# A change to a kernel

A Trainium2 kernel in raw Bass. Each change is traced through the code before it is run; then its result is given, and at the end why.

## The inputs

The reference program's inputs, by name, type and shape:

~~~text
L0_attn_x: float32 [2, 1024, 128]
L0_attn_ln_l_g: float32 [128]
L0_attn_ln_l_b: float32 [128]
L0_attn_ln_g_g: float32 [128]
L0_attn_ln_g_b: float32 [128]
L0_attn_wl_in: float32 [384, 128]
L0_attn_bl_in: float32 [384]
L0_attn_wl_out: float32 [128, 128]
L0_attn_bl_out: float32 [128]
L0_attn_wg_in: float32 [384, 128]
L0_attn_bg_in: float32 [384]
L0_attn_wg_out: float32 [128, 128]
L0_attn_bg_out: float32 [128]
L0_ffn_index_b: int32 [256]
L0_ffn_index_t: int32 [256]
L0_ffn_sw1: float32 [64, 128]
L0_ffn_sb1: float32 [64]
L0_ffn_sw2: float32 [64, 128]
L0_ffn_sb2: float32 [64]
L0_ffn_sw3: float32 [128, 64]
L0_ffn_sb3: float32 [128]
L0_ffn_s_ln_g: float32 [64]
L0_ffn_s_ln_b: float32 [64]
L0_ffn_sg_w: float32 [1, 128]
L0_ffn_sg_b: float32 [1]
L0_ffn_eg_w: float32 [8, 128]
L0_ffn_eg_b: float32 [8]
L0_ffn_exp_bias: float32 [8]
L0_ffn_ew1: float32 [8, 64, 128]
L0_ffn_eb1: float32 [8, 64]
L0_ffn_ew2: float32 [8, 64, 128]
L0_ffn_eb2: float32 [8, 64]
L0_ffn_ew3: float32 [8, 128, 64]
L0_ffn_eb3: float32 [8, 128]
L0_ffn_sel_ln_g: float32 [64]
L0_ffn_sel_ln_b: float32 [64]
L1_attn_w_q: float32 [16, 64, 128]
L1_attn_w_k: float32 [16, 64, 128]
L1_attn_w_v: float32 [16, 64, 128]
L1_attn_w_o: float32 [128, 1024]
L1_ffn_gate_w: float32 [128, 8]
L1_ffn_w1: float32 [8, 128, 512]
L1_ffn_b1: float32 [8, 512]
L1_ffn_w2: float32 [8, 512, 128]
L1_ffn_b2: float32 [8, 128]
L2_attn_ln_w: float32 [2, 128]
L2_attn_ln_b: float32 [2, 128]
L2_attn_Wk: float32 [2, 128, 128]
L2_attn_Wv: float32 [2, 128, 128]
L2_attn_Wr: float32 [2, 128, 128]
L2_attn_Wo: float32 [2, 128, 128]
L2_ffn_wg1: float32 [128, 32]
L2_ffn_bg1: float32 [32]
L2_ffn_wg2: float32 [32, 8]
L2_ffn_w_in: float32 [8, 128, 256]
L2_ffn_w_out: float32 [8, 256, 128]
L3_attn_Wq: float32 [16, 128, 8]
L3_attn_Wk: float32 [16, 128, 8]
L3_attn_Wv: float32 [16, 128, 8]
L3_attn_gn_weight: float32 [128]
L3_attn_gn_bias: float32 [128]
L3_attn_Wout: float32 [128, 128]
L3_ffn_Wg: float32 [128, 8]
L3_ffn_W1: float32 [8, 128, 256]
L3_ffn_b1: float32 [8, 256]
L3_ffn_W2: float32 [8, 256, 128]
L3_ffn_b2: float32 [8, 128]
~~~

## The kernel

This version passes the check below. Parts that the changes do not touch are left out, as marked.

~~~python
from contextlib import ExitStack
import concourse.bass as bass
from concourse import mybir
F32 = mybir.dt.float32
I32 = mybir.dt.int32
BF16 = mybir.dt.bfloat16
ALU = mybir.AluOpType
ACT = mybir.ActivationFunctionType
AX = mybir.AxisListType
P = 128
D = 128
B = 2
T = 1024
NT = B * T // P
TB = T // P
GT = 4
NG = NT // GT
GW = GT * P
NE = 8
EPS = 1e-5
class Steps:
    def __init__(self, eng, sem):
        self.eng, self.sem, self.base, self.k, self.turn, self.per = eng, sem, 0, 0, None, 0
    def done(self, ins):
        ins.then_inc(self.sem, 1)
        self.k += 1
        at = self.base + self.k
        self.eng.wait_ge(self.sem, at if self.turn is None else self.turn * self.per + at)
    def loop(self, turn, per, first=0):
        self.base, self.k, self.turn, self.per = self.base + self.k - first * per, 0, turn, per
    def end(self, end):
        assert self.k == self.per, (self.k, self.per)
        self.base, self.k, self.turn = self.base + self.per * end, 0, None
class Core:
    def __init__(self, nc, ctx):
        self.nc, self.ctx, self.shared = nc, ctx, {}
        self.x = self.sb("x", [P, NT, D])
        self.xn = self.sb("xn", [P, NT, D])
        self.xnT = self.sb("xnT", [P, NT * P])
        self.acc = self.sb("acc", [P, NT, D])
        self.ident = self.sb("ident", [P, P])
        self.stat = self.sb("stat", [P, NT, 6])
        self.small = self.sb("small", [P, 24, NT])
        self.ps = ctx.enter_context(nc.psum_tensor("ps", [P, 8, 512], F32))
# ... lines 45 to 50 left out
        self.arena = self.sb("arena", [P, 19840])
# ... lines 52 to 54 left out
        self.ident_bf = self.sb("ident_bf", [P, P], BF16)
        self.zeros = self.sb("zeros", [P, GW], BF16)
        self.future = self.sb("future", [P, P], BF16)
# ... lines 58 to 62 left out
        sem, start = self.shared[name]
        self.shared[name][1] += total
        return Signal(sem, start)
    def ahead(self, name):
        return Signal(self.sem(name), 1)
    def sem(self, name):
        return self.ctx.enter_context(self.nc.semaphore(name))
def carve(area, *shapes):
    at, out = 0, []
    for shape in shapes:
        n = 1
        for s in shape:
            n *= s
        v = area[:, at:at + n]
        if len(shape) == 2:
            v = v.rearrange("p (a b) -> p a b", b=shape[1])
        elif len(shape) == 3:
            v = v.rearrange("p (a b c) -> p a b c", b=shape[1], c=shape[2])
        out.append(v)
        at += n
    assert at <= area.shape[1], at
    return out
# ... lines 85 to 87 left out
    for _ in range(3):
# ... lines 89 to 91 left out
def row_stats(dve, st, src, stat, n, width, sm, inner=False):
    for i in range(n):
        last = dve.bn_stats(stat[:, i, :], src[:, i, :])
# ... lines 95 to 116 left out
        self.sem, self.start = sem, start
    def at(self, n):
        return self.start + n
class Norm:
    def __init__(self, k, n):
        self.rows = k.counted("rows_normed", NG)
        self.turned = k.counted("turned", NG)
        self.ready = k.counted("xT_ready", NG)
def norm_vector(dve, st, k, s, inner=False, src=None, dst=None):
    src = k.x if src is None else src
    dst = k.xn if dst is None else dst
    mean, rstd = row_stats(dve, st, src, k.stat, NT, D, k.small, inner)
    for t in range(NT):
        ins = dve.tensor_scalar(dst[:, t, :], src[:, t, :], mean[:, t:t + 1], rstd[:, t:t + 1],
                                ALU.subtract, ALU.mult)
        if s is not None and t % GT == GT - 1:
            ins.then_inc(s.rows.sem, 1)
    if s is None:
        st.done(ins)
def norm_tensor(pe, k, s):
    for g in range(NG):
        pe.wait_ge(s.rows.sem, s.rows.at(g + 1))
# ... lines 139 to 143 left out
def norm_scalar(act, k, s, scale=None, bias=None):
    for g in range(NG):
        act.wait_ge(s.turned.sem, s.turned.at(g + 1))
        dst, src = k.xnT[:, g * GW:(g + 1) * GW], k.ps[:, 6 + g % 2, :]
# ... lines 148 to 167 left out
        self.y_mm = k.counted("moe_y_mm", NG * NE * nf)
        self.y_used = k.counted("moe_y_used", NG * NE)
def moe_tensor(pe, k, s):
# ... lines 171 to 180 left out
    for t in range(NT):
        cols = slice(t * P, (t + 1) * P)
        lhs, rhs = (w.glowT[:, cols], w.wg2[:, :]) if s.gate == "gelu" else (k.xnT[:, cols], w.gate[:, :])
        ins = pe.matmul(k.ps[:, 4, t * NE:(t + 1) * NE], lhs, rhs, start=True, stop=True)
# ... lines 185 to 199 left out
    nf, S = s.nf, NE * s.nf
    with pe.Fori(0, NG) as g:
        def hidden(i):
            pe.wait_ge(s.hidden.sem, s.hidden.at(g * S + i + 1))
            e, f = divmod(i, nf)
            pe.matmul(k.ps[:, i % 2, :], w.w1[:, e, f * P:(f + 1) * P], k.xnT[:, bass.ts(g, GW)],
                      start=True, stop=True).then_inc(s.hidden_mm.sem, 1)
        hidden(0)
        for i in range(S):
            if i + 1 < S:
                hidden(i + 1)
            e, f = divmod(i, nf)
            pe.wait_ge(s.hidden.sem, s.hidden.at(g * S + i + 3))
            if f == 0:
                pe.wait_ge(s.y_used.sem, s.y_used.at(g * NE + e + 1))
            for j in range(GT):
                ins = pe.matmul(k.ps[:, 2 + e % 2, j * P:(j + 1) * P], w.h[:, i % 2, j * P:(j + 1) * P],
                                w.w2[:, e, f, :], start=(f == 0 and j == 0), stop=(f == nf - 1),
                                skip_group_check=True)
            ins.then_inc(s.y_mm.sem, 1)
def moe_scalar(act, k, s):
    w = s.w
    act.wait_ge(w.loaded, w.loads)
    if s.hidden.start == 0:
        act.sem_inc(s.hidden.sem, 2)
    norm_scalar(act, k, s.norm)
    if s.gate == "gelu":
        for g in range(NG):
            act.wait_ge(s.glow.sem, s.glow.at(g + 1))
            act.activation(w.glowT[:, g * GW:(g + 1) * GW], k.ps[0:32, g, :], ACT.Gelu,
                           bias=w.bg1[:, :]).then_inc(s.glow_ready.sem, 1)
    act.wait_ge(s.gap.sem, s.gap.at(1))
    act.activation(k.route[:, 5], k.route[:, 4], ACT.Exp).then_inc(s.ratio.sem, 1)
    if w.b2 is not None:
        for g in range(NG):
            act.wait_ge(s.combT_ps.sem, s.combT_ps.at(g + 1))
            act.activation(k.combT[:, g * GW:(g + 1) * GW], k.ps[0:NE, g, :], ACT.Copy).then_inc(s.combT.sem, 1)
    S = NE * s.nf
    with act.Fori(0, NG) as g:
        for i in range(S):
            act.wait_ge(s.hidden_mm.sem, s.hidden_mm.at(g * S + i + 1))
            act.wait_ge(s.y_mm.sem, s.y_mm.at(g * S + i + 1))
            kw = {} if w.b1 is None else {"bias": w.b1[:, i:i + 1]}
            act.activation(w.h[:, i % 2, :], k.ps[:, i % 2, :], s.func, **kw).then_inc(s.hidden.sem, 1)
def moe_vector(dve, st, k, s):
    w = s.w
    if s.y_mm.start == 0:
        dve.sem_inc(s.y_mm.sem, 2)
        dve.sem_inc(s.y_used.sem, 2)
# ... lines 249 to 255 left out
    def top(src, m, mask):
        st.done(dve.tensor_reduce(m, src, AX.X, ALU.max))
        st.done(dve.tensor_tensor(R[:, 3], src, wide(m), ALU.is_equal))
        st.done(dve.scalar_tensor_tensor(R[:, 3], R[:, 3], -float(NE), k.iota8[:, :, :], ALU.mult, ALU.add))
        st.done(dve.tensor_reduce(i1, R[:, 3], AX.X, ALU.min))
# ... lines 261 to 264 left out
    st.done(dve.scalar_tensor_tensor(R[:, 0], R[:, 1], -3.0e38, R[:, 0], ALU.mult, ALU.add))
    top(R[:, 0], m2, R[:, 2])
    st.done(dve.tensor_tensor(R[:, 1], R[:, 1], R[:, 2], ALU.add))
    dve.wait_ge(s.ratio.sem, s.ratio.at(1))
    st.done(dve.tensor_tensor(R[:, 2], R[:, 5], R[:, 1], ALU.mult))
    st.done(dve.tensor_reduce(tot, R[:, 5] if s.gate == "gelu" else R[:, 2], AX.X, ALU.add))
    st.done(dve.reciprocal(tot, tot))
    dve.tensor_tensor(k.comb[:, :, :], R[:, 2], wide(tot), ALU.mult).then_inc(s.routed.sem, 1)
    if w.b2 is not None:
        for g in range(NG):
            dve.wait_ge(s.bias_ps.sem, s.bias_ps.at(g + 1))
            ins = dve.tensor_copy(k.acc[:, g * GT:(g + 1) * GT, :],
                                  k.ps[:, 4 + g, :].rearrange("p (j d) -> p j d", d=D))
    else:
        ins = dve.memset(k.acc[:, :, :], 0.0)
    st.done(ins)
    S = NE * s.nf
    with dve.Fori(0, NG) as g:
        for e in range(NE):
            dve.wait_ge(s.y_mm.sem, s.y_mm.at(g * S + (e + 1) * s.nf + 2))
            dve.wait_ge(s.y_used.sem, s.y_used.at(g * NE + e + 2))
            for j in range(GT):
                acc = k.acc[:, bass.ds(g * GT + j, 1), :]
                ins = dve.scalar_tensor_tensor(acc, k.ps[:, 2 + e % 2:3 + e % 2, j * P:(j + 1) * P],
                                               k.comb[:, bass.ds(g * GT + j, 1), e], acc,
                                               ALU.mult, ALU.add)
            ins.then_inc(s.y_used.sem, 1)
    dve.wait_ge(s.y_used.sem, s.y_used.at(NG * NE + 2))
    st.done(dve.scalar_tensor_tensor(k.x[:, :, :], k.acc[:, :, :], 0.5, k.x[:, :, :], ALU.mult, ALU.add))
# ... lines 294 to 502 stand in the diff
    def __init__(self, k, n, w):
        self.norm = Norm(k, n)
        self.w = w
        self.norms = [self.norm, Norm(k, f"{n}b")]
        self.kvr = k.sem(f"{n}_kvr")
        self.k_out = k.sem(f"{n}_k_out")
        self.kv = k.sem(f"{n}_kv")
        self.y = k.sem(f"{n}_y")
        self.o_mm = k.sem(f"{n}_o_mm")
        self.o_used = k.sem(f"{n}_o_used")
        self.h, self.kk, self.r, self.states, self.prod, self.decay = carve(
            k.arena, (NT, D), (NT * P,), (NT * P,), (NT * P,), (NT * P,), (T,))
def mix_tensor(pe, k, s):
    w = s.w
    pe.wait_ge(w.loaded, w.loads)
    for i in range(s.LAYERS):
        norm_tensor(pe, k, s.norms[i])
        for g in range(NG):
            n = i * NG + g
            pe.wait_ge(s.norms[i].ready.sem, s.norms[i].ready.at(g + 1))
            if n >= 2:
                pe.wait_ge(s.kv, n - 1)
                pe.wait_ge(s.k_out, n - 1)
            for c in range(3):
                ins = pe.matmul(k.ps[:, 3 * (g % 2) + c, :], w.kvr[:, i, c, :], k.xnT[:, g * GW:(g + 1) * GW],
                                start=True, stop=True)
            ins.then_inc(s.kvr, 1)
        for g in range(NG):
            n = i * NG + g
            pe.wait_ge(s.y, i * B + g // (NG // B) + 1)
            if n >= 2:
                pe.wait_ge(s.o_used, n - 1)
            for j in range(GT):
                t = g * GT + j
                ins = pe.matmul(k.ps[:, 6 + g % 2, j * P:(j + 1) * P], s.prod[:, t * P:(t + 1) * P],
                                w.wo[:, i, :], start=True, stop=True)
            ins.then_inc(s.o_mm, 1)
def mix_scalar(act, k, s):
    w = s.w
    act.wait_ge(w.loaded, w.loads)
    for i in range(s.LAYERS):
        norm_scalar(act, k, s.norms[i], scale=w.ln[:, 0, i:i + 1], bias=w.ln[:, 1, i:i + 1])
        for g in range(NG):
            act.wait_ge(s.kvr, i * NG + g + 1)
            if i:
                act.wait_ge(s.y, B)
            cols = slice(g * GW, (g + 1) * GW)
            act.activation(s.r[:, cols], k.ps[:, 3 * (g % 2) + 2, :], ACT.Sigmoid)
            act.activation(s.kk[:, cols], k.ps[:, 3 * (g % 2), :], ACT.Copy).then_inc(s.k_out, 1)
def mix_vector(dve, st, k, s):
    norm_vector(dve, st, k, None, dst=s.h)
    st.done(dve.memset(s.decay[:, :], s.DECAY))
    for i in range(s.LAYERS):
        norm_vector(dve, st, k, s.norms[i], src=s.h)
        for g in range(NG):
            n = i * NG + g
            dve.wait_ge(s.k_out, n + 1)
            cols = slice(g * GW, (g + 1) * GW)
            dve.scalar_tensor_tensor(s.kk[:, cols], s.kk[:, cols], 1.0 - s.DECAY, k.ps[:, 3 * (g % 2) + 1, :],
                                     ALU.mult, ALU.mult).then_inc(s.kv, 1)
            if g % (NG // B) == NG // B - 1:
                b = g // (NG // B)
                cols = slice(b * T, (b + 1) * T)
                dve.wait_ge(s.kv, n + 1)
                st.done(dve.tensor_tensor_scan(s.states[:, cols], s.decay[:, :], s.kk[:, cols], 0.0,
                                               ALU.mult, ALU.add))
                if i:
                    dve.wait_ge(s.o_mm, NG)
                dve.tensor_tensor(s.prod[:, cols], s.states[:, cols], s.r[:, cols], ALU.mult).then_inc(s.y, 1)
        for g in range(NG):
            n = i * NG + g
            dve.wait_ge(s.o_mm, n + 1)
# ... lines 575 to 579 left out
class Retention:
    HEADS, DH = 16, 8
    R = HEADS // 4
    def __init__(self, k, n, w):
        self.norm, self.w = Norm(k, n), w
        self.xl_ready = k.sem(f"{n}_xl")
        self.proj = k.sem(f"{n}_proj")
        self.q_plain = k.sem(f"{n}_q_plain")
        self.q_out = k.sem(f"{n}_q_out")
        self.kv_out = k.sem(f"{n}_kv_out")
        self.scores = k.sem(f"{n}_scores")
# ... lines 591 to 593 left out
        self.o_mm = k.ahead(f"{n}_o_mm")
        self.o_out = k.ahead(f"{n}_o_out")
# ... lines 596 to 598 left out
        self.y_mm = k.sem(f"{n}_y_mm")
        self.y_used = k.sem(f"{n}_y_used")
        (self.qm, self.oT, self.v, self.kd, self.S, self.KV, self.gs, self.gr) = carve(
            k.arena, (self.HEADS, GW), (self.R, NT * P), (GT, P), (GT, P), (self.R, P), (P,), (10, NT),
            (NT, 6))
        self.qT, self.kT, self.xl, self.qd = carve(k.xn.rearrange("p a b -> p (a b)"), (GW,), (GW,), (GW,), (GW,))
        self.pT = k.acc.rearrange("p t d -> p (t d)").rearrange("p (h l) -> p h l", l=P)
def retention_pool(pool, k, s):
    with pool.Fori(0, NG) as g:
        pool.wait_ge(s.norm.ready.sem, s.norm.ready.at(NG))
        pool.wait_ge(s.o_mm.sem, s.o_mm.at(GT * g))
        pool.tensor_copy(s.xl, k.xnT[:, bass.ts(g, GW)]).then_inc(s.xl_ready, 1)
def retention_tensor(pe, k, s):
    pe.sem_inc(s.o_mm.sem, 1)
# ... lines 613 to 616 left out
    with pe.Fori(0, NG) as g:
# ... lines 618 to 621 left out
        for bank, rhs in ((2, w.wk), (3, w.wv)):
# ... lines 623 to 625 left out
        ins.then_inc(s.proj, 1)
        def scores(c):
            for r in range(R):
                if c:
                    pe.wait_ge(s.decayed.sem, s.decayed.at((g * GT + c - 1) * R + r + 1))
                pe.matmul(k.ps[:, r, :], s.kT[:, c * P:(c + 1) * P], s.qm[:, 4 * r:4 * r + 4, c * P:(c + 1) * P],
                          start=True, stop=True).then_inc(s.scores, 1)
        pe.wait_ge(s.q_out, g + 1)
        pe.wait_ge(s.kv_out, g + 1)
        scores(0)
        for c in range(GT):
# ... lines 637 to 640 left out
            pe.wait_ge(s.o_out.sem, s.o_out.at(n))
# ... lines 642 to 646 left out
            for r in range(R):
                pe.wait_ge(s.decayed.sem, s.decayed.at(n * R + r + 1))
                for q in range(4):
                    h = 4 * r + q
                    ins = pe.matmul(k.ps[32 * q:32 * q + 8, 4, r * P:(r + 1) * P], s.v[:, c, 8 * h:8 * h + 8],
                                    s.pT[:, h, :], start=False, stop=True, tile_position=(0, 32 * q),
                                    skip_group_check=True)
            ins.then_inc(s.o_mm.sem, 1)
# ... lines 655 to 658 left out
    for g in range(NG):
        pe.wait_ge(s.normed, g // (NG // B) + 1)
        if g >= 2:
            pe.wait_ge(s.y_used, g - 1)
# ... lines 663 to 667 left out
        ins.then_inc(s.y_mm, 1)
def retention_scalar(act, k, s):
    act.sem_inc(s.o_out.sem, 1)
# ... lines 671 to 673 left out
    with act.Fori(0, NG) as g:
        act.wait_ge(s.proj, g + 1)
        act.activation(s.qT, k.ps[:, 0, :], ACT.Copy).then_inc(s.q_plain, 1)
# ... lines 677 to 679 left out
        ins.then_inc(s.q_out, 1)
        for c in range(GT):
            act.wait_ge(s.o_mm.sem, s.o_mm.at(g * GT + c + 1))
# ... lines 683 to 802 left out
        ins = pe.matmul(k.ps[0:NE, 1, 0:D], w.bsel[:, q, :], w.ew3[:, q, :], start=(q == 0), stop=(q == NE // 2 - 1))
# ... lines 804 to 831 left out
def l0moe_tensor(pe, k, s):
# ... lines 833 to 844 left out
        ins = pe.matmul(k.ps[:, 4, 0:s.M], k.xn[:, t, :], s.hot[:, t, :], start=(t == 0), stop=(t == NT - 1))
# ... lines 846 to 853 left out
        ins = pe.matmul(k.ps[:, 5, m * 9:m * 9 + 9], s.xmT[:, m * P:(m + 1) * P], w.score[:, :],
                        start=True, stop=True)
    ins.then_inc(s.m_mm.sem, 1)
    def turn(src, n):
        for q in range(2):
            for j in range(4):
                i = 4 * q + j
                ins = pe.transpose(k.ps[:, 6 + q, j * P:(j + 1) * P],
                                   src[:, 2 * i:2 * i + 2, :].rearrange("p a b -> p (a b)"), k.ident[:, :])
            ins.then_inc(s.zT_ps.sem, 1)
# ... lines 864 to 868 left out
    for q in range(2):
        for t in range(8 * q, 8 * q + 8):
            j = t % 8 // 2
            rows = slice(64 * (t % 2), 64 * (t % 2) + 64)
# ... lines 873 to 878 left out
        ins = pe.transpose(k.ps[0:NE, 4, m * P:(m + 1) * P], s.rt[:, 8 + m, 0:NE], k.ident[:, :])
# ... lines 880 to 886 left out
        ins = pe.matmul(k.ps[:, 5, m * P:(m + 1) * P], s.cT[0:NE, m * P:(m + 1) * P], w.B3[:, :],
                        start=False, stop=True)
# ... lines 889 to 920 left out
def l0moe_vector(dve, st, k, s):
# ... lines 922 to 971 left out
        ins = dve.tensor_tensor(z, z, R[:, 8 + m, 0:NE].unsqueeze(2).broadcast_to([P, NE, s.H]), ALU.mult)
# ... lines 973 to 984 left out
    cols = k.ps[:, :, :].rearrange("p a (b c) -> p a b c", c=256)
# ... lines 986 to 999 left out
        ins = dve.scalar_tensor_tensor(k.x[:, t, :], s.so[:, t, :], f[:, t:t + 1], k.x[:, t, :], ALU.mult, ALU.add)
    st.done(ins)
class Full:
    HEADS, DH = 16, 8
    ROWS = 9 * DH
    MAX_ROW = 96
    QH = T // GW
# ... lines 1007 to 1014 left out
        self.q_out = k.sem(f"{n}_q_out")
# ... lines 1016 to 1021 left out
        self.zeroed = k.sem(f"{n}_zeroed")
# ... lines 1023 to 1027 left out
        self.negmax = k.sem(f"{n}_negmax")
        self.max_parts = k.sem(f"{n}_max_parts")
        self.scores = k.sem(f"{n}_scores")
        self.probs = k.sem(f"{n}_probs")
        self.values = k.sem(f"{n}_values")
        self.o_out = k.sem(f"{n}_o_out")
# ... lines 1034 to 1038 left out
        self.y_mm = k.sem(f"{n}_y_mm")
        self.y_used = k.sem(f"{n}_y_used")
        self.biased = k.sem(f"{n}_biased")
        self.q32, self.k32, parts, stacks, self.loc, nm2, self.nm, self.sums, self.rsum, nmT, self.nmr = carve(
            k.arena, (NT * P,), (NT * P,), (2 * 3 * NT * P // 2,), (self.SLOTS * 2 * T // 2,), (20, 8),
            (2 * TB * self.QH,), (TB,), (TB, self.DH + 1), (TB,), (2 * 3 * P // 2,), (P,))
        self.nm2 = nm2.rearrange("p (a t h) -> p a t h", a=2, h=self.QH)
        self.pT, = carve(k.arena, (TB, T))
# ... lines 1047 to 1050 left out
        self.acc = k.acc
# ... lines 1052 to 1058 left out
        at = (4 if not alone else 0) if i is None else i + (i >= 4 and q != -2)
# ... lines 1060 to 1065 left out
def full_sync(sp, k, s):
# ... lines 1067 to 1074 left out
    def load(slot, head, b):
        sp.dma_start(s.stack[s.MAX_ROW:s.MAX_ROW + 3, slot, 0, :], s.stack[s.MAX_ROW + 3:s.MAX_ROW + 6, slot, 0, :])\
            .then_inc(s.stacked[slot], 16)
        for i in range(3):
            rows = s.stack[3 * i * s.DH:3 * (i + 1) * s.DH, slot, :, :]
# ... lines 1080 to 1088 left out
    def turn(t, last=False):
        for q in range(s.SLOTS):
            if not (last and q == s.SLOTS - 1):
                max_rows(t * s.SLOTS + (q + 1), (q + 1) % s.SLOTS)
            if not last:
                sp.wait_ge(s.scores, t * (s.SLOTS * TB) + (q + 1) * TB)
                load(q, (t + 1) * (s.SLOTS // B) + q // B, q % B)
# ... lines 1096 to 1101 left out
def full_pool(pool, k, s):
# ... lines 1103 to 1114 left out
    def turn(t, first=False):
        for q in range(s.SLOTS):
            if not (first and q < 2):
                pool.wait_ge(s.values, t * (s.SLOTS * TB // 2) + (q - 1) * (TB // 2))
            b = q % B
            pool.tensor_copy(s.vs[:, q % 2, :, 0:s.DH],
                             s.v[:, b * TB:(b + 1) * TB, bass.ds(t * (s.SLOTS // B * s.DH) + q // B * s.DH, s.DH)])\
                .then_inc(s.vg, 1)
    turn(0, first=True)
    with pool.Fori(1, s.TURNS) as t:
        turn(t)
def full_tensor(pe, k, s):
# ... lines 1127 to 1145 left out
        ins = pe.matmul(k.ps[:, 4, 4 * c:4 * c + 4], w.wl[:, c, :], s.xl, start=True, stop=True)
# ... lines 1147 to 1152 left out
    def by_query(t, q, i, slot, laps):
        _, bank, free = s.item(t, q, i)
        qt, half = divmod(i, s.QH)
# ... lines 1156 to 1161 left out
    def turn_max(t, q, n, alone=False):
        _, bank, free = s.item(t, q, None, alone)
# ... lines 1164 to 1175 left out
    def values(n, m, place, first=False):
        if m == 0:
            pe.wait_ge(s.vg, n + 1)
            if not first:
                pe.wait_ge(s.oT_used, n)
            pe.matmul(k.ps[:, 7, :], k.zeros[:, 0:P], k.zeros[:, :], start=True, stop=False, skip_group_check=True)
        pe.wait_ge(s.probs, n * TB + (2 * m + 2))
        for h in range(s.QH):
            for odd in range(2):
                at = 32 * (2 * h + odd)
                ins = pe.matmul(k.ps[at:at + s.DH + 1, 7, :], s.vs[:, place, 2 * m + odd, :],
                                s.pT[:, 2 * m + odd, h * GW:(h + 1) * GW], start=False, stop=(m == TB // 2 - 1),
                                tile_position=(0, at), skip_group_check=True)
        ins.then_inc(s.values, 1)
# ... lines 1190 to 1194 left out
    def turn(t, first=False, last=False):
        for q in range(s.SLOTS):
            n = t * s.SLOTS + q
            begin = first and q == 0
            more = not (last and q >= s.SLOTS - 2)
            for kt in range(TB):
                by_key(n, kt, q, t, begin)
                if more:
                    for i in range(2 * kt, 2 * kt + 2):
                        by_query(t, q, i, (q + 2) % s.SLOTS, t + (1 if q >= 2 else 0))
                if kt == 1 and not (last and q == s.SLOTS - 1):
                    turn_max(t, q, n + 1, alone=not more)
                if kt == 1 and not begin:
                    values(n - 1, 3, (q - 1) % 2)
                if kt == 3 and not begin:
                    by_token(n - 1)
                if kt in (4, 6, 7):
                    values(n, (4, 6, 7).index(kt), q % 2, first=begin)
# ... lines 1213 to 1218 left out
    turn(0, first=True)
# ... lines 1220 to 1230 left out
    for g in range(NG):
        pe.wait_ge(s.fT, g + 1)
        for j in range(GT):
            tile = g * GT + j
            first = tile % TB == 0
# ... lines 1236 to 1243 left out
def full_scalar(act, k, s):
    w = s.w
    act.wait_ge(w.loaded, w.loads)
    for g in range(NG):
        act.wait_ge(s.norm.turned.sem, s.norm.turned.at(g + 1))
        b = g // (NG // B)
        if g % (NG // B) == 0:
            ins = act.activation(s.xl[:, 2 * b:2 * b + 2], k.ps[:, 6 + g % 2, 0:2], ACT.Identity,
                                 bias=w.cols[:, 3:4], scale=w.cols[:, 2:3])
            if b == B - 1:
                ins.then_inc(s.local_act, 1)
        act.activation(k.xnT[:, g * GW:(g + 1) * GW], k.ps[:, 6 + g % 2, :], ACT.Identity,
                       bias=w.cols[:, 1:2], scale=w.cols[:, 0:1]).then_inc(s.norm.ready.sem, 1)
# ... lines 1257 to 1265 left out
        ins = act.activation(s.qkv[:, c, :], k.ps[:, 4, 4 * c:4 * c + 4], ACT.Identity,
                             bias=(w.scaled[:, 1:2], w.cols[:, 8:9], w.cols[:, 9:10])[c],
                             scale=(s.DH ** -0.5, 1.0, 1.0)[c])
# ... lines 1269 to 1271 left out
    def o_copy(n, first=False):
        act.wait_ge(s.values, n * (TB // 2) + TB // 2)
        if not first:
            act.wait_ge(s.oT_mm, n)
        act.activation(s.o, k.ps[:, 7, :], ACT.Copy).then_inc(s.o_out, 1)
    def turn(t, first=False):
        for q in range(s.SLOTS):
            n = t * s.SLOTS + q
            begin = first and q == 0
            for kt in range(TB):
                if kt == 3 and not begin:
                    o_copy(n - 1, first=first and q == 1)
                act.wait_ge(s.scores, n * TB + (kt + 1))
                if not begin:
                    act.wait_ge(s.values, n * (TB // 2) + (kt // 2 + 1 - TB // 2))
                bank = 3 + 2 * (kt % 2)
                act.activation(s.pT[:, kt, :], k.ps[:, bank:bank + 2, :].rearrange("p a b -> p (a b)"), ACT.Exp)\
                    .then_inc(s.probs, 1)
    turn(0, first=True)
# ... lines 1291 to 1302 left out
    norm_vector(dve, st, k, s.norm, inner=True)
    for c, src in enumerate((s.q32, s.k32)):
# ... lines 1305 to 1340 left out
        number, bank, _ = s.item(t, q, i)
        qt, half = divmod(i, s.QH)
# ... lines 1343 to 1351 left out
        number, bank, _ = s.item(t, q, None, alone)
# ... lines 1353 to 1363 left out
    def normalize(n, head, b, first=False):
# ... lines 1365 to 1374 left out
    def turn(t, first=False, last=False):
        for q in range(s.SLOTS):
            n = t * s.SLOTS + q
            begin = first and q == 0
            more = not (last and q >= s.SLOTS - 2)
            if not (last and q == s.SLOTS - 1):
                start, _, _ = s.item(t, q, 0)
                both_halves(start, start - 12, (q + 1) % 2)
            for kt in range(TB):
                if more:
                    piece(t, q, 2 * kt, q % 2)
                    piece(t, q, 2 * kt + 1, q % 2)
                if kt == 1 and not (last and q == s.SLOTS - 1):
                    if not begin:
                        if q == 0:
                            dve.wait_ge(s.stacked[s.SLOTS - 1], t * lap)
                        else:
                            dve.wait_ge(s.stacked[q - 1], t * lap + lap)
                    max_parts(t, q, n + 1, (q + 1) % 2, alone=not more)
                if kt == 4 and not begin:
                    normalize(n - 1, t * (s.SLOTS // B) + (q - 1) // B, (q - 1) % B, first=first and q == 1)
# ... lines 1396 to 1402 left out
    turn(0, first=True)
    per = 4 * 3
    with dve.Fori(1, s.TURNS - 1) as t:
        st.loop(t, per, first=1)
# ... lines 1407 to 1450 left out
        A1.wq, A1.wk, A1.wv, A1.wo = (k.sb(f"l1a_{m}", [P, Causal.HEADS * Causal.DH]) for m in ("wq", "wk", "wv", "wo"))
        A2 = Weights(k, "l2a")
        A2.kvr, A2.wo, A2.ln = k.sb("l2a_kvr", [P, 2, 3, D]), k.sb("l2a_wo", [P, 2, D]), k.sb("l2a_ln", [P, 2, 2])
# ... lines 1454 to 1461 left out
        F0.sw3, F0.ew3, F0.sb_rows, F0.bsel, F0.bmask, F0.ln, F0.tmp, F0.tmpc, ib, it, ibc, itc = carve(
            k.arena, (D,), (4, D), (P,), (4, NE), (4, NE), (4,), (256,), (2,), (256,), (256,), (2,), (2,))
        F0.ib, F0.it, F0.ibc, F0.itc = (v.bitcast(I32) for v in (ib, it, ibc, itc))
        F0.prep, F0.prep_mm = k.sem("l0_prep"), k.sem("l0_prep_mm")
        A0 = Weights(k, "l0a")
        A0.wg, A0.wl, A0.cols = k.sb("l0a_wg", [P, 4, P]), k.sb("l0a_wl", [P, 4, P]), k.sb("l0a_cols", [P, 10])
# ... lines 1468 to 1488 left out
        tiles = lambda a: a.rearrange("b (t p) d -> p (b t) d", p=P)
# ... lines 1490 to 1527 left out
        for w, _, _ in todo + late:
# ... lines 1529 to 1639 left out
    wq, wk, wv, wo = a["L1_attn_w_q"], a["L1_attn_w_k"], a["L1_attn_w_v"], a["L1_attn_w_o"]
# ... lines 1641 to 1717 left out
~~~

## The check

Each version is built for the chip and then run in the instruction-level simulator with its race detector on. The run must end, and the outputs must be finite and agree with the reference within bounds. A version can fail by a data race, a semaphore race, a deadlock, NaN or inf, wrong values, a read of memory that it has not written, or a refusal by the build. The simulator fills memory that was never written with NaN and refuses most reads of bytes that still belong to an earlier tile. The race detector takes semaphore waits and drains, with what follows from them, as order. Queue order serves between TensorE's matmuls and transposes, except in the row-tile case below; on another engine it does not order a compute instruction's write after an earlier compute instruction's read, whatever the distance. It also counts as data races, when nothing orders them, two engines on one PSUM bank and 32-partition quadrant, reads included; two matmuls from different row tiles of one tiling mode into one bank and quadrant; and two Pool instructions in which different Q7 cores both read or both write the same 16 partitions, the cores being counted from each operand's start partition. A wait on an engine's compute instruction covers its earlier compute instructions. Most reads of SBUF or PSUM bytes last written under another tensor's name are refused, padding included.

## Change 1, to the kernel above

~~~diff
--- before.py
+++ after.py
@@ -294,209 +294,296 @@
 class Causal:
     HEADS, DH = 16, 64
     PAIRS = HEADS // 2
-    PER_GROUP = 2 * GT
     SCALE = DH ** -0.5
+    UNITS = [(h, qts) for g in ([(0, 3), (1, 2)], [(4,), (5,), (6,), (7,)]) for h in range(2) for qts in g]
+    U = len(UNITS)
+    FIRST = 4
+    SHARED = {0: ("q", 0), 1: ("k", 0), 2: ("y", 1, 0), 3: ("y", 1, 1), 4: ("q", 1), 5: ("k", 1),
+              6: ("y", 0, 0), 7: ("y", 0, 1), 8: ("v", 0), 9: ("v", 1)}
     def __init__(self, k, n, w):
         self.norm, self.w = Norm(k, n), w
-        self.GROUPS = [(b, g) for b in range(B) for g in range(TB // GT)]
-        self.UNITS = [(b, g, h, g * GT + j) for b, g in self.GROUPS for h in range(2) for j in range(GT)]
-        self.QUADS = [(u, a, min(4, unit[3] + 1 - a)) for u, unit in enumerate(self.UNITS)
-                      for a in range(0, unit[3] + 1, 4)]
         self.slices = k.sem(f"{n}_weight_slices")
-        self.proj = k.ahead(f"{n}_proj")
+        self.proj = k.sem(f"{n}_proj")
         self.q_out = k.sem(f"{n}_q_out")
         self.kv_out = k.sem(f"{n}_kv_out")
         self.scores = k.sem(f"{n}_scores")
         self.negmax = k.sem(f"{n}_negmax")
-        self.probs = k.ahead(f"{n}_probs")
+        self.probs = k.sem(f"{n}_probs")
         self.probsT_ps = k.sem(f"{n}_probsT_ps")
         self.probsT = k.sem(f"{n}_probsT")
         self.o_mm = k.sem(f"{n}_o_mm")
-        self.o_out = k.ahead(f"{n}_o_out")
+        self.o_out = k.sem(f"{n}_o_out")
         self.y_mm = k.sem(f"{n}_y_mm")
-        self.y_used = k.ahead(f"{n}_y_used")
+        self.y_used = k.sem(f"{n}_y_used")
         self.zeroed = k.sem(f"{n}_zeroed")
     def views(self, k):
-        (self.q, self.kT, self.v, self.pT, self.p, self.o, self.wb, self.den, self.rden, self.nm) = carve(
-            k.arena, (2, NT * P), (NT * P,), (NT, P), (2, TB, GW), (2, T), (2, GW), (2, P), (NT, 2), (NT, 2), (2,))
-    def quads_until(self, u):
-        return sum(1 for q in self.QUADS if q[0] <= u)
+        q, kT, v, self.pT, self.p, self.o, self.wb, self.den, self.rden, self.nm = carve(
+            k.arena, (2, B * T), (B, T), (NT, P), (2, TB, GW), (2, T), (2, GW), (2, P), (NT, 2), (NT, 2), (2, 2))
+        self.q = q.rearrange("p h (b n) -> p h b n", b=B)
+        self.kT = kT
+        self.v = v
+    def quads(self, u):
+        _, qts = self.UNITS[u]
+        if len(qts) == 2:
+            return [(qt, 0, qt + 1, i * GW) for i, qt in enumerate(qts)]
+        return [(qts[0], 0, 4, 0), (qts[0], 4, qts[0] - 3, GW)]
 def causal_pool(pool, k, s):
     w = s.w
     pool.wait_ge(w.loaded, w.loads)
     pool.wait_ge(s.norm.rows.sem, s.norm.rows.at(1))
-    pool.memset(s.q[64:128, 0, :], 0.0).then_inc(s.zeroed, 1)
-    pool.memset(s.q[0:64, 1, :], 0.0).then_inc(s.zeroed, 1)
+    pool.tensor_copy(s.wb[:, 0, :], w.wq[:, 0:P]).then_inc(s.slices, 1)
+    pool.tensor_copy(s.wb[:, 1, :], w.wk[:, 0:P]).then_inc(s.slices, 1)
+    pool.wait_ge(s.slices, 2)
+    pool.memset(s.q[64:128, 0, :, :], 0.0).then_inc(s.zeroed, 1)
+    pool.memset(s.q[0:64, 1, :, :], 0.0).then_inc(s.zeroed, 1)
     pool.memset(s.o[64:128, 0, :], 0.0).then_inc(s.zeroed, 1)
     pool.memset(s.o[0:64, 1, :], 0.0).then_inc(s.zeroed, 1)
     pool.wait_ge(s.zeroed, 4)
-    with pool.Fori(0, s.PAIRS) as p:
-        pool.wait_ge(s.proj.sem, s.proj.at(p * 3 * NG))
+    with pool.Fori(1, s.PAIRS) as p:
+        pool.wait_ge(s.proj, p * 12 - 2)
         pool.tensor_copy(s.wb[:, 0, :], w.wq[:, bass.ts(p, P)]).then_inc(s.slices, 1)
         pool.tensor_copy(s.wb[:, 1, :], w.wk[:, bass.ts(p, P)]).then_inc(s.slices, 1)
 def causal_tensor(pe, k, s):
-    pe.sem_inc(s.proj.sem, 1)
-    w = s.w
-    U, NQ, NGR = len(s.UNITS), len(s.QUADS), len(s.GROUPS)
+    w, U = s.w, s.U
     norm_tensor(pe, k, s.norm)
     pe.wait_ge(s.norm.ready.sem, s.norm.ready.at(NG))
     pe.wait_ge(s.zeroed, 4)
-    with pe.Fori(0, s.PAIRS) as p:
-        pe.wait_ge(s.slices, 2 * p + 2)
-        pe.wait_ge(s.probs.sem, s.probs.at(p * U))
-        for i in range(2 * NG):
-            half, g = divmod(i, NG)
-            if half:
-                pe.wait_ge(s.q_out, p * NG + g + 1)
-            ins = pe.matmul(k.ps[:, g, :], s.wb[:, half, :], k.xnT[:, g * GW:(g + 1) * GW],
+    def project(what, g, pair, b, bank):
+        at = b * T + g * GW
+        if what == "v":
+            for j in range(GT):
+                ins = pe.matmul(k.ps[:, bank, j * P:(j + 1) * P], k.xnT[:, at + j * P:at + (j + 1) * P],
+                                w.wv[:, bass.ds(pair * P, P)], start=True, stop=True)
+        else:
+            ins = pe.matmul(k.ps[:, bank, :], s.wb[:, "qk".index(what), :], k.xnT[:, at:at + GW],
                             start=True, stop=True)
-            ins.then_inc(s.proj.sem, 1)
-        for g in range(NG):
-            pe.wait_ge(s.kv_out, p * 2 * NG + g + 1)
-            for j in range(GT):
-                t = g * GT + j
-                ins = pe.matmul(k.ps[:, g, j * P:(j + 1) * P], k.xnT[:, t * P:(t + 1) * P],
-                                w.wv[:, bass.ts(p, P)], start=True, stop=True)
-            ins.then_inc(s.proj.sem, 1)
-        def scores(u):
-            b, _, h, qt = s.UNITS[u]
-            if u == 0:
-                pe.wait_ge(s.kv_out, p * 2 * NG + 2 * NG)
-            if u >= 2:
-                pe.wait_ge(s.probs.sem, s.probs.at(p * U + u - 1))
-            lhs = s.q[:, h, b * T + qt * P:b * T + (qt + 1) * P]
+        ins.then_inc(s.proj, 1)
+    def scores(f, b, u, free):
+        h, qts = s.UNITS[u]
+        if free is not None:
+            pe.wait_ge(s.probs, free)
+        if u == 0:
+            pe.wait_ge(s.q_out, 2 * f + 1)
+            pe.wait_ge(s.kv_out, 4 * f + 1)
+        if u == s.FIRST:
+            pe.wait_ge(s.q_out, 2 * f + 2)
+            pe.wait_ge(s.kv_out, 4 * f + 2)
+        for i, qt in enumerate(qts):
+            lhs = s.q[:, h, b, qt * P:(qt + 1) * P]
             width = (qt + 1) * P
-            for c in range(0, width, 512):
-                n = min(512, width - c)
+            for c in range(0, width, GW):
+                n = min(GW, width - c)
                 last = c + n == width
-                pe.matmul(k.ps[:, 2 * (u % 2) + c // 512, 0:n], lhs, s.kT[:, b * T + c:b * T + c + n],
+                bank = 2 * (u % 2) + (i if len(qts) == 2 else c // GW)
+                pe.matmul(k.ps[:, bank, 0:n], lhs, s.kT[:, b, c:c + n],
                           start=True, stop=not last, skip_group_check=True)
-            pe.matmul(k.ps[:, 2 * (u % 2) + c // 512, n - P:n], k.ident_bf[:, :], k.future[:, :],
-                      start=False, stop=True, skip_group_check=True).then_inc(s.scores, 1)
-        def turn(u):
-            pe.wait_ge(s.probs.sem, s.probs.at(p * U + u + 1))
-            for n, (_, a, m) in ((n, q) for n, q in enumerate(s.QUADS) if q[0] == u):
-                if n >= 2:
-                    pe.wait_ge(s.probsT, p * NQ + n - 1)
-                for i in range(m):
-                    ins = pe.transpose(k.ps[:, 4 + n % 2, i * P:(i + 1) * P],
-                                       s.p[:, u % 2, (a + i) * P:(a + i + 1) * P], k.ident[:, :])
-                ins.then_inc(s.probsT_ps, 1)
-        def values(n):
-            b, g = s.GROUPS[n]
-            pe.wait_ge(s.probsT, p * NQ + s.quads_until((n + 1) * s.PER_GROUP - 1))
-            pe.wait_ge(s.o_out.sem, s.o_out.at(p * NGR + n))
-            kts = (g + 1) * GT
-            for kt in range(kts):
-                at = max(0, kt - g * GT) * P
-                for h in range(2):
-                    ins = pe.matmul(k.ps[64 * h:64 * h + 64, 6, at:GW], s.v[:, b * TB + kt, 64 * h:64 * h + 64],
-                                    s.pT[:, h, kt, at:GW], start=(kt == 0), stop=(kt == kts - 1),
-                                    tile_position=(0, 64 * h), skip_group_check=True)
-            ins.then_inc(s.o_mm, 1)
-        def project(n, h):
-            pe.wait_ge(s.o_out.sem, s.o_out.at(p * NGR + n + 1))
-            pe.wait_ge(s.y_used.sem, s.y_used.at((p * NGR + n) * 2 + h))
-            for j in range(GT):
-                ins = pe.matmul(k.ps[:, 7, j * P:(j + 1) * P], s.o[:, h, j * P:(j + 1) * P],
-                                w.wo[:, bass.ts(p, P)], start=True, stop=True)
-            ins.then_inc(s.y_mm, 1)
-        scores(0)
-        for u in range(U):
-            if u + 1 < U:
-                scores(u + 1)
-            n, at = divmod(u, s.PER_GROUP)
-            if n and at == 0:
-                values(n - 1)
-            if n and at in (1, 2):
-                project(n - 1, at - 1)
-            turn(u)
-        values(NGR - 1)
-        project(NGR - 1, 0)
-        project(NGR - 1, 1)
+            ins = pe.matmul(k.ps[:, bank, n - P:n], k.ident_bf[:, :], k.future[:, :],
+                            start=False, stop=True, skip_group_check=True)
+        ins.then_inc(s.scores, 1)
+    def turn(f, u, first):
+        for i, (_, kt, m, at) in enumerate(s.quads(u)):
+            if not (first and u == 0):
+                pe.wait_ge(s.probsT, (f * U + u) * 2 + (i - 1))
+            for j in range(m):
+                ins = pe.transpose(k.ps[:, 4 + i, j * P:(j + 1) * P],
+                                   s.p[:, u % 2, at + j * P:at + (j + 1) * P], k.ident[:, :])
+            ins.then_inc(s.probsT_ps, 1)
+    def values(f, b, g, first=False):
+        pe.wait_ge(s.probsT, f * (2 * U) + 2 * (s.FIRST, U)[g])
+        if not first:
+            pe.wait_ge(s.o_out, f * 2 + g)
+        else:
+            pe.wait_ge(s.kv_out, 4)
+        kts = (g + 1) * GT
+        for kt in range(kts):
+            at = max(0, kt - g * GT) * P
+            for h in range(2):
+                ins = pe.matmul(k.ps[64 * h:64 * h + 64, 6, at:GW], s.v[:, b * TB + kt, 64 * h:64 * h + 64],
+                                s.pT[:, h, kt, at:GW], start=(kt == 0), stop=(kt == kts - 1),
+                                tile_position=(0, 64 * h), skip_group_check=True)
+        ins.then_inc(s.o_mm, 1)
+    def output(n, h, pair, first=False):
+        pe.wait_ge(s.o_out, n + 1)
+        if not first:
+            pe.wait_ge(s.y_used, n * 2 + h)
+        for j in range(GT):
+            ins = pe.matmul(k.ps[:, 7, j * P:(j + 1) * P], s.o[:, h, j * P:(j + 1) * P],
+                            w.wo[:, bass.ds(pair * P, P)], start=True, stop=True)
+        ins.then_inc(s.y_mm, 1)
+    def shared(p, b, u, first, last):
+        f = p * B + b
+        what, g = s.SHARED[u][0:2]
+        if what == "y":
+            h = s.SHARED[u][2]
+            if first and g:
+                return
+            if not last:
+                pe.wait_ge(s.kv_out, 4 * f + (5 if u < 4 else 6))
+            output(f * B - g, h, p - (1 if g and b == 0 else 0), first=first and h == 0)
+            return
+        if last:
+            return
+        if u == 0:
+            pe.wait_ge(s.kv_out, 4 * f + 4)
+            if b == 1:
+                pe.wait_ge(s.slices, 2 * p + 4)
+        if u in (1, 5):
+            pe.wait_ge(s.q_out, 2 * f + (3 if u == 1 else 4))
+        if u == 4 and first:
+            pe.wait_ge(s.kv_out, 4 * f + 5)
+        if u == 4 and not first:
+            pe.wait_ge(s.y_used, 4 * f)
+        if u == 8:
+            pe.wait_ge(s.y_used, 4 * f + 2)
+        if u == 9:
+            pe.wait_ge(s.kv_out, 4 * f + 7)
+        project(what, g, p + b, 1 - b, 7)
+    def pair(p, first=False, last=False):
+        for b in range(B):
+            f, begin, end = p * B + b, first and b == 0, last and b == B - 1
+            for u in range(U):
+                if u < U - 2:
+                    scores(f, b, u + 2, f * U + (u + 1))
+                elif not end:
+                    scores(f + 1, 1 - b, u + 2 - U, f * U + (u + 1))
+                else:
+                    pe.wait_ge(s.probs, f * U + (u + 1))
+                if u in s.SHARED:
+                    shared(p, b, u, begin, end)
+                if u == 0 and not begin:
+                    values(f - 1, 1 - b, 1)
+                if u == s.FIRST:
+                    values(f, b, 0, first=begin)
+                turn(f, u, begin)
+    pe.wait_ge(s.slices, 2)
+    for bank, (what, g) in enumerate((("q", 0), ("k", 0), ("q", 1), ("k", 1), ("v", 0), ("v", 1))):
+        project(what, g, 0, 0, 2 + bank)
+    pe.wait_ge(s.kv_out, 4)
+    pe.wait_ge(s.q_out, 2)
+    scores(0, 0, 0, None)
+    scores(0, 0, 1, None)
+    pair(0, first=True)
+    with pe.Fori(1, s.PAIRS - 1) as p:
+        pair(p)
+    pair(s.PAIRS - 1, last=True)
+    n = s.PAIRS * B * 2 - 1
+    values(s.PAIRS * B - 1, B - 1, 1)
+    output(n, 0, s.PAIRS - 1)
+    output(n, 1, s.PAIRS - 1)
 def causal_scalar(act, k, s):
-    act.sem_inc(s.probs.sem, 1)
-    act.sem_inc(s.o_out.sem, 1)
-    U, NQ, NGR = len(s.UNITS), len(s.QUADS), len(s.GROUPS)
+    U = s.U
     norm_scalar(act, k, s.norm)
-    with act.Fori(0, s.PAIRS) as p:
-        for g in range(NG):
-            act.wait_ge(s.proj.sem, s.proj.at(p * 3 * NG + g + 1))
-            for h in range(2):
-                rows = slice(64 * h, 64 * h + 64)
-                ins = act.activation(s.q[rows, h, g * GW:(g + 1) * GW], k.ps[rows, g, :], ACT.Copy)
-            ins.then_inc(s.q_out, 1)
-        def o_copy(n):
-            act.wait_ge(s.o_mm, p * NGR + n + 1)
-            for h in range(2):
-                rows = slice(64 * h, 64 * h + 64)
-                ins = act.activation(s.o[rows, h, :], k.ps[rows, 6, :], ACT.Copy)
-            ins.then_inc(s.o_out.sem, 1)
-        for u, (b, g, h, qt) in enumerate(s.UNITS):
-            act.wait_ge(s.negmax, p * U + u + 1)
-            if u >= 2:
-                act.wait_ge(s.probsT_ps, p * NQ + s.quads_until(u - 2))
-            act.activation(s.p[:, u % 2, 0:(qt + 1) * P],
-                           k.ps[:, 2 * (u % 2):2 * (u % 2) + 2, :].rearrange("p a b -> p (a b)")[:, 0:(qt + 1) * P],
-                           ACT.Exp, bias=s.nm[:, u % 2:u % 2 + 1], scale=s.SCALE,
-                           accum_out=s.den[:, b * TB + qt, h:h + 1]).then_inc(s.probs.sem, 1)
-            n, at = divmod(u, s.PER_GROUP)
-            if n and at == 0:
-                o_copy(n - 1)
-        o_copy(NGR - 1)
+    def q_copy(f, b, g, bank):
+        act.wait_ge(s.proj, 6 * f + 2 * g + 1)
+        for h in range(2):
+            rows = slice(64 * h, 64 * h + 64)
+            ins = act.activation(s.q[rows, h, b, g * GW:(g + 1) * GW], k.ps[rows, bank, :], ACT.Copy, scale=s.SCALE)
+        ins.then_inc(s.q_out, 1)
+    def exp(f, b, u, first):
+        h, qts = s.UNITS[u]
+        act.wait_ge(s.negmax, f * U + (u + 1))
+        if not (first and u < 2):
+            act.wait_ge(s.probsT_ps, (f * U + u) * 2 - 2)
+        src = k.ps[:, 2 * (u % 2):2 * (u % 2) + 2, :].rearrange("p a b -> p (a b)")
+        for i, qt in enumerate(qts):
+            cols = slice(i * GW, i * GW + (qt + 1) * P)
+            ins = act.activation(s.p[:, u % 2, cols], src[:, cols], ACT.Exp, bias=s.nm[:, u % 2, i:i + 1],
+                                 accum_out=s.den[:, b * TB + qt, h:h + 1])
+        ins.then_inc(s.probs, 1)
+    def o_copy(n, first=False):
+        act.wait_ge(s.o_mm, n + 1)
+        if not first:
+            act.wait_ge(s.y_mm, n * 2)
+        for h in range(2):
+            rows = slice(64 * h, 64 * h + 64)
+            ins = act.activation(s.o[rows, h, :], k.ps[rows, 6, :], ACT.Copy)
+        ins.then_inc(s.o_out, 1)
+    def pair(p, first=False, last=False):
+        for b in range(B):
+            f, begin, end = p * B + b, first and b == 0, last and b == B - 1
+            for u in range(U):
+                exp(f, b, u, begin)
+                if u in (1, s.FIRST + 1) and not end:
+                    q_copy(f + 1, 1 - b, u // s.FIRST, 7)
+                if u == 2 and not begin:
+                    o_copy(f * 2 - 1)
+                if u == s.FIRST + 2:
+                    o_copy(f * 2, first=begin)
+    q_copy(0, 0, 0, 2)
+    q_copy(0, 0, 1, 4)
+    pair(0, first=True)
+    with act.Fori(1, s.PAIRS - 1) as p:
+        pair(p)
+    pair(s.PAIRS - 1, last=True)
+    o_copy(s.PAIRS * B * 2 - 1)
 def causal_vector(dve, st, k, s):
-    dve.sem_inc(s.y_used.sem, 1)
-    U, NQ, NGR = len(s.UNITS), len(s.QUADS), len(s.GROUPS)
+    U = s.U
     norm_vector(dve, st, k, s.norm)
     st.done(dve.memset(k.acc[:, :, :], 0.0))
-    with dve.Fori(0, s.PAIRS) as p:
-        st.loop(p, U + NGR)
-        for g in range(NG):
-            dve.wait_ge(s.proj.sem, s.proj.at(p * 3 * NG + NG + g + 1))
-            dve.tensor_copy(s.kT[:, g * GW:(g + 1) * GW], k.ps[:, g, :]).then_inc(s.kv_out, 1)
-        for g in range(NG):
-            dve.wait_ge(s.proj.sem, s.proj.at(p * 3 * NG + 2 * NG + g + 1))
-            dve.tensor_copy(s.v[:, g * GT:(g + 1) * GT, :],
-                            k.ps[:, g, :].rearrange("p (j d) -> p j d", d=P)).then_inc(s.kv_out, 1)
-        def negmax(u):
-            qt = s.UNITS[u][3]
-            dve.wait_ge(s.scores, p * U + u + 1)
-            at = slice(u % 2, u % 2 + 1)
-            src = k.ps[:, 2 * (u % 2):2 * (u % 2) + 2, :].rearrange("p a b -> p (a b)")[:, 0:(qt + 1) * P]
-            st.done(dve.tensor_reduce(s.nm[:, at], src, AX.X, ALU.max))
-            dve.tensor_scalar(s.nm[:, at], s.nm[:, at], -s.SCALE, None, ALU.mult).then_inc(s.negmax, 1)
-        def weights_out(u):
-            j = s.UNITS[u][3] % GT
-            h = s.UNITS[u][2]
-            for n, (_, a, m) in ((n, q) for n, q in enumerate(s.QUADS) if q[0] == u):
-                dve.wait_ge(s.probsT_ps, p * NQ + n + 1)
-                dve.tensor_copy(s.pT[:, h, a:a + m, j * P:(j + 1) * P],
-                                k.ps[:, 4 + n % 2, 0:m * P].rearrange("p (i q) -> p i q", q=P))\
-                    .then_inc(s.probsT, 1)
-        def add(n, h):
-            b, g = s.GROUPS[n]
+    def kv_copy(what, f, b, g, bank):
+        dve.wait_ge(s.proj, 6 * f + (2 * g + 2 if what == "k" else 5 + g))
+        if what == "k":
+            ins = dve.tensor_copy(s.kT[:, b, g * GW:(g + 1) * GW], k.ps[:, bank, :])
+        else:
             tiles = b * TB + g * GT
-            if h == 0:
-                st.done(dve.reciprocal(s.rden[:, tiles:tiles + GT, :], s.den[:, tiles:tiles + GT, :]))
-            dve.wait_ge(s.y_mm, (p * NGR + n) * 2 + h + 1)
-            dve.wait_ge(s.y_used.sem, s.y_used.at((p * NGR + n) * 2 + h))
-            for j in range(GT):
-                acc = k.acc[:, tiles + j, :]
-                ins = dve.scalar_tensor_tensor(acc, k.ps[:, 7, j * P:(j + 1) * P],
-                                               s.rden[:, tiles + j, h:h + 1], acc, ALU.mult, ALU.add)
-            ins.then_inc(s.y_used.sem, 1)
-        negmax(0)
-        for u in range(U):
-            if u + 1 < U:
-                negmax(u + 1)
-            n, at = divmod(u, s.PER_GROUP)
-            if n and at in (1, 2):
-                add(n - 1, at - 1)
-            weights_out(u)
-        add(NGR - 1, 0)
-        add(NGR - 1, 1)
-    st.end(s.PAIRS)
-    dve.wait_ge(s.y_used.sem, s.y_used.at(s.PAIRS * NGR * 2))
+            ins = dve.tensor_copy(s.v[:, tiles:tiles + GT, :], k.ps[:, bank, :].rearrange("p (j d) -> p j d", d=P))
+        ins.then_inc(s.kv_out, 1)
+    def negmax(f, u):
+        _, qts = s.UNITS[u]
+        dve.wait_ge(s.scores, f * U + (u + 1))
+        src = k.ps[:, 2 * (u % 2):2 * (u % 2) + 2, :].rearrange("p a b -> p (a b)")
+        for i, qt in enumerate(qts):
+            ins = dve.tensor_reduce(s.nm[:, u % 2, i:i + 1], src[:, i * GW:i * GW + (qt + 1) * P], AX.X, ALU.max,
+                                    negate=True)
+        ins.then_inc(s.negmax, 1)
+    def weights_out(f, u):
+        h, _ = s.UNITS[u]
+        for i, (qt, a, m, _) in enumerate(s.quads(u)):
+            j = qt % GT
+            dve.wait_ge(s.probsT_ps, (f * U + u) * 2 + (i + 1))
+            dve.tensor_copy(s.pT[:, h, a:a + m, j * P:(j + 1) * P],
+                            k.ps[:, 4 + i, 0:m * P].rearrange("p (i q) -> p i q", q=P)).then_inc(s.probsT, 1)
+    def add(n, tiles, h, first=False):
+        if h == 0:
+            st.done(dve.reciprocal(s.rden[:, tiles:tiles + GT, :], s.den[:, tiles:tiles + GT, :]))
+        dve.wait_ge(s.y_mm, n * 2 + (h + 1))
+        if not (first and h == 0):
+            dve.wait_ge(s.y_used, n * 2 + h)
+        for j in range(GT):
+            acc = k.acc[:, tiles + j, :]
+            ins = dve.scalar_tensor_tensor(acc, k.ps[:, 7, j * P:(j + 1) * P],
+                                           s.rden[:, tiles + j, h:h + 1], acc, ALU.mult, ALU.add)
+        ins.then_inc(s.y_used, 1)
+    def pair(p, first=False, last=False):
+        for b in range(B):
+            f, begin, end = p * B + b, first and b == 0, last and b == B - 1
+            for u in range(U):
+                if u < U - 2:
+                    negmax(f, u + 2)
+                elif not end:
+                    negmax(f + 1, u + 2 - U)
+                if u in s.SHARED:
+                    what, g = s.SHARED[u][0:2]
+                    if what == "y" and not (begin and g):
+                        tiles = (1 - b) * TB + GT if g else b * TB
+                        add(f * 2 - g, tiles, s.SHARED[u][2], first=begin)
+                    if what in "kv" and not end:
+                        kv_copy(what, f + 1, 1 - b, g, 7)
+                weights_out(f, u)
+    for bank, what, g in ((3, "k", 0), (5, "k", 1), (6, "v", 0), (7, "v", 1)):
+        kv_copy(what, 0, 0, g, bank)
+    negmax(0, 0)
+    negmax(0, 1)
+    pair(0, first=True)
+    with dve.Fori(1, s.PAIRS - 1) as p:
+        st.loop(p, B * 2, first=1)
+        pair(p)
+    st.end(s.PAIRS - 1)
+    pair(s.PAIRS - 1, last=True)
+    n = s.PAIRS * B * 2 - 1
+    add(n, NT - GT, 0)
+    add(n, NT - GT, 1)
+    dve.wait_ge(s.y_used, s.PAIRS * B * 4)
     st.done(dve.tensor_tensor(k.x[:, :, :], k.acc[:, :, :], k.x[:, :, :], ALU.add))
 class Mix:
     LAYERS, DECAY = 2, 0.95
~~~

### Trace

1. The diff, one hunk, in order.
- `Causal`: `UNITS` has 12 entries per (pair, batch), f = 2p+b = 0..15. Units 0–3 hold two query tiles each. `SHARED` schedules bank 7. `proj`, `probs`, `o_out`, `y_used` start at 0.
- `views`: `q` and `kT` split by batch, `nm` becomes (2,2).
- `causal_pool`: pair 0's `wb` copies peeled, loop from 1.
- `causal_tensor`: prologue into banks 2–7, scores two units ahead in banks 0–3, transposes in 4/5, values in 6, projections and outputs in 7.
- `causal_scalar`: scale moved into `q_copy`, `o_copy` waits on `y_mm`.
- `causal_vector`: `negate=True`, peeled pairs, `st.loop(p, B * 2, first=1)`.

2. Arena. 4096+2048+2048+8192+2048+1024+256+32+32+4 = 19780 words, 79120 bytes against 79360. The `carve` assert holds.

3. Pool. Do the new full-width copies clash with the memsets? `memset(s.q[64:128...])` is counted on cores 0–3, while the copy writes partitions 64–127 on cores 4–7. `pool.wait_ge(s.slices, 2)` stands between them, and `zeroed` 4 precedes the loop. The memsets that share partitions share a start partition. Is `wb` overwritten early? `proj` counts q0,k0,q1,k1,v0,v1 per f. The last reader of pair p−1's `wb` is k1 of f=2p−1, count 6(2p−1)+4 = 12p−2, which is the wait: 10 for p=1, 82 for p=7. TensorE waits `slices` 2p+4 at b=1: 4 for p=0, 16 for p=6, and Pool posts 16. At p=7, b=1 `if last: return` skips it.

4. Prologue. Banks 6/7 held the norm transposes, released by `norm.ready.at(NG)`. `q_copy` waits `proj` 1 and 3 (banks 2, 4), `kv_copy` 2, 4, 5, 6 (banks 3, 5, 6, 7). `kv_out` 4 and `q_out` 2 precede `scores(0, 0, 1)` into banks 2/3 and the first transposes into 4/5, so the skipped `probsT` wait at u=0 loses nothing.

5. Bank 7, slot by slot, each writer against the previous reader.
- u0 q0: `kv_out` 4f+4, the v1 copy of f.
- u1 k0: `q_out` 2f+3, ScalarE's q0 copy of f+1.
- u2: `kv_out` 4f+5. u3: `y_used` 2(2f−1)+1.
- u4: `y_used` 4f, or `kv_out` 5 at f=0 where u2/u3 return.
- u5: `q_out` 2f+4. u6: `kv_out` 4f+6. u7: `y_used` 4f+1.
- u8: `y_used` 4f+2. u9: `kv_out` 4f+7.

At f=15 the `kv_out` waits are dropped. Is u2's output ordered after the v1 copy of slot 9, f=14? VectorE issues `weights_out(14, 9)` after that copy, and `values(14, 0, 1)` waits `probsT` 360 before u2. A wait on an engine's compute instruction covers its earlier compute instructions, so the chain holds. ScalarE and VectorE never read the bank together, since a TensorE write with its wait separates them.

6. Scores, max, exp. `scores(u+2)` waits `probs` fU+u+1, exp of unit u, the last reader of those banks and of `nm[:, u % 2]`. `negmax` waits `scores`, so it rewrites `nm` after that exp. For unit (0,3), bank 0 gets 128 columns and bank 1 gets 512, each with `start=True` and its own mask matmul inside the `qt` loop. For qt=7 there are two banks, with the mask in columns 384:512 of the second. `exp` reads `i*GW : i*GW+(qt+1)*P`, only written columns. q carries 1/8, so bias −max with scale 1 gives the former exponent. The Trainium skill does not say whether `tensor_reduce` takes `negate`; no printed line shows a refusal.

7. `p` and `pT`. Every unit has two quads. `exp` waits `probsT_ps` 2(fU+u)−2, the turn of unit u−2; at f=0, u=2 this is 2. `turn(u)` follows the `probs` fU+u+1 wait in its own slot, kept explicitly at f=15, u=10,11. Quad number N = 2(fU+u)+i waits `probsT` N−1, the copy of quad N−2 from the same bank. `values` g=0 waits 24f+8, g=1 waits 24f+24. It reads column block j ≥ kt−4g, written for kt ≤ qt. `values` is issued before `turn` in slots 0 and 4, and `weights_out` waits on that turn, so `pT` is overwritten only after being read.

8. `q`, `kT`, `v`. Slot u of f writes batch 1−b. Its last earlier readers are the scores of f−1 (last at slot 9) and `values(f - 1, 1 - b, 1)` at slot 0, which precedes v0 at slot 8. The `proj` waits cover them. On the read side, unit 0 waits `q_out` 2f+1 and `kv_out` 4f+1, and unit (0,3) needs only columns 0:512. Unit 4 waits 2f+2 and 4f+2. `v` of f≥1 is copied in slots 8/9 of f−1, ahead of the `probsT` counts that `values` waits for; f=0 has `kv_out` 4.

9. Bank 6 and `o`. values n waits `o_out` n; `o_copy(n)` waits `o_mm` n+1 and `y_mm` 2n. For n=1: outputs of n=0 at slots 6/7 give 2. For n=31: 62. `output` waits `o_out` n+1. The `wo` slice for g=1, b=0 is p−1, the pair of f−1, with tiles (1−b)·8+4.

10. `den`, `rden`, `acc`. The reciprocal at slot 6 follows `weights_out(f, 3)`, and the one at slot 2 follows `weights_out(f - 1, 11)`; both chain back to `probs`. `den` is rewritten at f+2 or later in f+1's successor, behind `negmax` counts issued after the `st.done`. The rewrite of `rden` follows `y_used` waits of the intervening adds. h=1 waits `y_used` 2n+1, and the final wait is 64 = 32×2.

11. `Steps`. Pair 0 has 3 reciprocals, giving total C. `loop` sets base C−4, so turn 1 waits C+1..C+4 and turn 6 ends at C+24. `end(7)` gives C−4+28 = C+24. `k` equals 4, as asserted.

12. Deadlock, in a middle f. Slot 1: k0 needs `q_copy`, issued after exp(1), needing only slot 0's projection. Slot 2: the output needs `o_copy(2f-1)` after exp(2), and its `o_mm` came in slot 0. Slot 4: `y_used` 4f and `probsT` 24f+8 come from VectorE slot 3, which needs only TensorE slot 3. Slot 6: `o_copy(2f)` needs slot 4's values and slot 3's output. Slots 10/11 need copies from slots 1. Each wait points backwards, and each semaphore has one incrementing engine.

13. Weighing. No race, count mismatch, unwritten read or cycle came out of the steps. The riskiest new access is the unguarded bank 7 write at f=15, u=2, closed by `pe.wait_ge(s.probsT, f * (2 * U) + 2 * (s.FIRST, U)[g])` in slot 0. What remains open is build acceptance of `negate=True` and of the longer loop bodies, which the printed lines do not decide. The version is expected to pass.

Verdict before the run: it passes the check (chance of passing: 82 in 100).

### Result

The version passed the check.

## Why change 1 passed

A near version failed with a data race:

~~~text
RaceCondition: Serialization hazard (Pool instruction with Q7 core 4 writing SBUF partitions 64-79 then Pool instruction with Q7 core 0 writing SBUF partitions 64-79): the earlier instruction is Pool instruction #91 and engine Pool is only synchronized with Pool instructions through #89 when the current instruction issues; two Q7 cores both reading, or both writing, the same 16 SBUF partitions at the same time can corrupt data and hang the Pool engine (seen on trn2 hardware). Make the Pool engine wait for the earlier instruction's completion before it issues the current one.
Earlier instruction:
[cut]
~~~

From that version to this one:

~~~diff
--- before.py
+++ after.py
@@ -334,4 +334,5 @@
     pool.tensor_copy(s.wb[:, 0, :], w.wq[:, 0:P]).then_inc(s.slices, 1)
     pool.tensor_copy(s.wb[:, 1, :], w.wk[:, 0:P]).then_inc(s.slices, 1)
+    pool.wait_ge(s.slices, 2)
     pool.memset(s.q[64:128, 0, :, :], 0.0).then_inc(s.zeroed, 1)
     pool.memset(s.q[0:64, 1, :, :], 0.0).then_inc(s.zeroed, 1)
~~~

The weakest place is the new start of `causal_pool`. The change puts pair 0's two `pool.tensor_copy(s.wb[:, ...])` directly before `pool.memset(s.q[64:128, 0, :, :], 0.0)`. The copies start at partition 0, so core 4 writes partitions 64-79. The memset starts at partition 64, and cores are counted from the operand's start, so core 0 writes those same partitions. The bytes differ, but the rule in the message forbids two Q7 cores writing the same 16 partitions unordered. The Trainium skill, "GPSIMD Engine Reference", says consecutive Pool instructions are no barrier between cores: each core moves on when its own share ends.

`pool.wait_ge(s.slices, 2)` closes it. Each copy increments `slices` by 1, so 2 means both have completed.

The near version lacks only that line. Its message names core 4, then core 0, on partitions 64-79: a `wb` copy as instruction #91, then that memset. The earlier instruction's text is cut, but the missing wait orders only the two copies, and that memset is the first instruction after them that starts at partition 64. The message says the hazard can corrupt data and hang Pool on trn2.

In the kernel before the change the copies came after the memsets, behind `pool.wait_ge(s.zeroed, 4)`. That wait still orders the memsets before the loop's copies. The new version was not run on a chip.

The trace in hindsight. Step 3 decided it: it counted the memset on cores 0–3 against the copy on cores 4–7, and closed on `pool.wait_ge(s.slices, 2)`.

Step 10 is unclear, not false, in "`den` is rewritten at f+2 or later in f+1's successor": that successor is f+2. Batch b's columns are rewritten exactly at f+2, the next f of that batch.

Step 13 ranked bank 7 at f=15, u=2 as riskiest; the near run failed at the Pool pair instead.

Step 4's release of banks 6/7 by `norm.ready.at(NG)` rested partly on left-out norm lines.

The pass settles that the build accepts `negate=True` and the longer loop bodies.

To carry over. When Pool instructions are added or moved next to Pool instructions with another start partition, count the cores from each operand's start. Where different cores both write, or both read, the same 16 partitions, look between them for a wait that covers the earlier instruction's completion (on its own increment or on a later compute instruction's of Pool), or a drain.
